# A change to a kernel

A Trainium2 kernel in raw Bass. Each change is traced through the code before it is run; then its result is given, and at the end why.

## The kernel

This version passes the check below. Parts that the changes do not touch are left out, as marked.

~~~python
import concourse.bass as bass
from concourse import mybir
from contextlib import ExitStack
def gnn_kernel(nc, a, out, stop=""):
    f32, i32, u32, bf16 = mybir.dt.float32, mybir.dt.int32, mybir.dt.uint32, mybir.dt.bfloat16
    ALU = mybir.AluOpType
    ACT = mybir.ActivationFunctionType
    AX = mybir.AxisListType
    P = 128
    N, D = a["x"].shape
    E = a["src"].shape[0]
    TYPES = a["L1_gnn_Wk"].shape[0]
    RELS, HEADS, DK, _ = a["L1_gnn_rel_att"].shape
    EPS = 1e-5
    WINDOWS = -(-N // P)
# ... lines 16 to 19 left out
    GROUP = 4
    SLOTS = 4
    ITER = GROUP * SLOTS
    STEPS = -(-(CHUNKS + WINDOWS - 1) // ITER) * ITER
    ITERS = STEPS // ITER
    TILES = -(-STEPS // P)
    TSTEPS = TILES * P
    FAR = 1 << 20
    BIG = 1e30
    RW = D + 1
    AW = D + HEADS
    BODY = 7
    assert WINDOWS % BODY == 0 and D == P and TSTEPS > STEPS and FAR > N + P
    WB = WINDOWS // BODY
    HALVES = ((0, 4), (4, 3))
    BLKS = P // HEADS
    BLK = STEPS * P // BLKS
# ... lines 37 to 39 left out
    sb = lambda name, shape, dt: top.enter_context(nc.sbuf_tensor(name, shape, dt))
    held = []
    def sem(name):
        held.append(nc.alloc_semaphore(name))
        return held[-1]
# ... lines 45 to 49 left out
    with top:
# ... lines 51 to 59 left out
        score_rows = dram("score_rows", (STEPS * HEADS, P), f32)
# ... lines 61 to 68 left out
        window_of = sb("window_of", [1, TSTEPS], i32)
        idx = sb("idx", [P, SLOTS, GROUP], u32)
        ring_mem = sb("ring_mem", [P, ITER * 2 * D], f32)
        onehot = sb("onehot", [P, 2, GROUP, P], f32)
        acc_mem = sb("acc_mem", [P, WINDOWS * AW], f32)
        wide_mem = sb("wide_mem", [P, max(2 * WINDOWS * D, BLK + 2)], f32)
        att_mem = sb("att_mem", [P, STEPS * HEADS], f32)
        reset = sb("reset", [P, BLK + 2], bf16)
        psum = top.enter_context(nc.psum_tensor("psum", [P, 4096], f32))
        def carver(region, start=0):
            at = [start]
            def carve(columns, rows=P):
                at[0] += columns
                assert at[0] <= region.shape[1]
                return region[0:rows, at[0] - columns:at[0]]
            return carve
        m_pool, m_act, m_pe, m_dve = (top.enter_context(nc.semaphore(f"waited_{e}"))
                                      for e in ("pool", "act", "pe", "dve"))
        acc = acc_mem[:, :].rearrange("p (w c) -> p w c", c=AW)
        xs = att_mem[:, 0:WINDOWS * D].rearrange("p (w d) -> p w d", d=D)
        hT = wide_mem[:, 0:WINDOWS * D].rearrange("p (w d) -> p w d", d=D)
        hrow = wide_mem[:, WINDOWS * D:2 * WINDOWS * D].rearrange("p (w d) -> p w d", d=D)
        sage_ring = ring_mem[:, 0:ITER * RW].rearrange("p (s c) -> p s c", c=RW)
        def bank(i, n=1):
            return psum[:, 512 * i:512 * (i + n)]
        def windows(array, first, n):
            return array[:, bass.ds(first, n), :].rearrange("p w d -> p (w d)")
# ... lines 96 to 101 stand in the diff
        limit = att_mem[:, 320:320 + WINDOWS - 1]
        turn = att_mem[:, 384:384 + WINDOWS - 1]
        below = att_mem[:, 448:448 + WINDOWS - 1]
        step_no = att_mem[:, 512:512 + TILES]
        win_no = att_mem[:, 544:544 + TILES]
        win_no_i = att_mem[:, 576:576 + TILES].bitcast(i32)
        win_base = att_mem[:, 608:608 + TILES]
        chunk_no = att_mem[:, 640:640 + TILES].bitcast(u32)
        compare = att_mem[:, 1024:1024 + TILES * (WINDOWS - 1)]
        edges_i = att_mem[:, 2048:2048 + TILES * 3 * P].rearrange("p (t a e) -> p t a e", a=3, e=P).bitcast(i32)
        dst_f = wide_mem[:, 0:TILES * P].rearrange("p (t e) -> p t e", e=P)
# ... lines 113 to 117 left out
        last_in, tabs, counted, chunk_ready = sem("last_in"), sem("tabs"), sem("counted"), sem("chunk_ready")
# ... lines 119 to 121 left out
        sources = (a["dst"], a["src"], a["edge_type_4"])
        with nc.Block() as block:
# ... lines 124 to 140 left out
            def _(sp):
                for n, source in enumerate(sources):
# ... lines 143 to 155 left out
                sp.wait_ge(tabs, 1)
                sp.dma_start(window_row.rearrange("(t p) -> p t", p=P), win_no_i,
# ... lines 158 to 164 left out
                sp.dma_start(window_of[:, :], window_row.rearrange("(a s) -> a s", a=1)).then_inc(window_in, 16)
                sp.wait_ge(window_in, 16)
            @block.vector
            def _(dve):
# ... lines 169 to 180 left out
                step(nc.vector.tensor_copy(last_dst, last_dst_i))
                c = compare.rearrange("p (w t) -> p w t", t=TILES)
                step(nc.vector.tensor_tensor(c, last_dst.unsqueeze(1).to_broadcast([P, WINDOWS - 1, TILES]),
                                             limit.unsqueeze(2).to_broadcast([P, WINDOWS - 1, TILES]), ALU.is_lt))
                step(nc.vector.tensor_reduce(below, c, AX.X, ALU.add))
                dve.wait_ge(counted, 1)
                step(nc.vector.scalar_tensor_tensor(turn, limit, 1.0 / P, bank(0)[:, 0:WINDOWS - 1],
                                                    ALU.mult, ALU.add))
                c = compare.rearrange("p (t w) -> p t w", t=TILES)
                step(nc.vector.tensor_tensor(c, turn.unsqueeze(1).to_broadcast([P, TILES, WINDOWS - 1]),
                                             step_no.unsqueeze(2).to_broadcast([P, TILES, WINDOWS - 1]), ALU.is_le))
# ... lines 192 to 198 stand in the diff
                nc.vector.tensor_copy(src_f, edges_i[:, :, 1, :])
                step(nc.vector.tensor_copy(st_f, edges_i[:, :, 2, :]))
                nc.vector.tensor_tensor(place_f, dst_f, win_base.unsqueeze(2).to_broadcast([P, TILES, P]),
                                        ALU.subtract)
                nc.vector.scalar_tensor_tensor(st_f, src_f, float(RELS), st_f, ALU.mult, ALU.add
                                               ).then_inc(tables_f, 1)
                for t in range(TILES):
                    for n, table in enumerate((place_T, src_T, srctype_T)):
                        j = 3 * t + n
                        dve.wait_ge(turned_over, j + 1)
# ... lines 209 to 211 left out
            def _(pe):
# ... lines 213 to 216 left out
                for t in range(TILES):
                    for n, table in enumerate((place_f, src_f, st_f)):
# ... lines 219 to 223 left out
        def norm_block(tag, table, x_source):
            carve = carver(att_mem, WINDOWS * D)
            mean, rstd = carve(WINDOWS), carve(WINDOWS)
            stage = carve(8 * P).rearrange("p (b c) -> p b c", b=2)
# ... lines 228 to 235 left out
            bc = lambda v: v.unsqueeze(2).to_broadcast([P, WINDOWS, D])
            with nc.Block() as block:
                @block.sync
                def _(sp):
                    if x_source is not None:
# ... lines 241 to 250 left out
                    sp.wait_ge(x_in, 32 if x_source is not None else 16)
                @block.vector
                def _(dve):
                    if x_source is not None:
                        nc.vector.memset(xs[:, WINDOWS - 1, :], 0.0).then_inc(x_zero, 1)
                        dve.wait_ge(x_in, 32)
                    nc.vector.tensor_reduce(mean, xs, AX.X, ALU.add).then_inc(chain, 1)
                    dve.wait_ge(chain, 1)
                    nc.vector.tensor_scalar(mean, mean, 1.0 / D, None, ALU.mult).then_inc(chain, 1)
# ... lines 260 to 262 left out
                    nc.vector.tensor_reduce(rstd, square, AX.X, ALU.add).then_inc(chain, 1)
                    dve.wait_ge(chain, 3)
                    nc.vector.tensor_scalar(rstd, rstd, 1.0 / D, EPS, ALU.mult, ALU.add
# ... lines 266 to 278 left out
                def _(act):
# ... lines 280 to 283 left out
                    with act.Fori(0, WB) as i:
                        for b, (first, n) in enumerate(HALVES):
                            after(act, hT_psum, i * 2 + b + 1, m_act)
                            nc.scalar.activation(windows(hT, i * BODY + first, n), bank(b)[:, 0:n * P], ACT.Copy
                                                 ).then_inc(hT_done, 1)
                @block.tensor
                def _(pe):
                    pe.wait_ge(h_done, 1)
                    pe.sem_inc(hT_done, 2)
                    with pe.Fori(0, WB) as i:
                        for b, (first, n) in enumerate(HALVES):
                            pe.wait_ge(hT_done, i * 2 + b + 1)
                            pe.wait_ge(staged, i * 2 + b + 1)
                            for j in range(n):
                                last = nc.tensor.transpose(bank(b)[:, j * P:(j + 1) * P],
                                                           stage[:, b, j * P:(j + 1) * P], ident[:, :])
                            last.then_inc(hT_psum, 1)
        def sage_edges(l):
            idx_ready, onehot_ready = sem(f"idx_ready{l}"), sem(f"onehot_ready{l}")
            gathered = [sem(f"gathered{l}_{h}") for h in range(SLOTS)]
            groups_summed, added = sem(f"groups_summed{l}"), sem(f"added{l}")
            part = lambda m: bank(2 * (m % 2), 2).rearrange("p (u c) -> p u c", c=2 * D)
            with nc.Block() as block:
                @block.scalar
                def _(act):
                    with act.Fori(0, ITERS) as k:
                        for h in range(SLOTS):
                            m = k * SLOTS + h
                            after(act, groups_summed, m + 1, m_act)
                            nc.scalar.activation(idx[:, h, :], src_T[:, bass.ds(m * GROUP, GROUP)], ACT.Copy
                                                 ).then_inc(idx_ready, 1)
                @block.gpsimd
                def _(pool):
                    with pool.Fori(0, ITERS) as k:
                        for h in range(SLOTS):
                            after(pool, idx_ready, k * SLOTS + h + 1, m_pool)
# ... lines 320 to 325 left out
                def _(pe):
                    pe.sem_inc(groups_summed, SLOTS)
                    with pe.Fori(0, ITERS) as k:
                        for h in range(SLOTS):
                            m = k * SLOTS + h
                            pe.wait_ge(onehot_ready, m + 1)
                            pe.wait_ge(added, m * GROUP + GROUP)
                            pe.wait_ge(gathered[h], (k + 1) * (16 * GROUP))
                            for u in range(GROUP):
                                last = nc.tensor.matmul(part(h)[:, u, 0:RW], onehot[:, h % 2, u, :],
                                                        sage_ring[:, h * GROUP + u, :], start=True, stop=True)
                            last.then_inc(groups_summed, 1)
                @block.vector
                def _(dve):
                    def make_onehot(m, h):
                        nc.vector.tensor_tensor(
                            onehot[:, h % 2, :, :],
                            place_T[:, bass.ds(m * GROUP, GROUP)].unsqueeze(2).to_broadcast([P, GROUP, P]),
                            iota_row[:, :].unsqueeze(1).to_broadcast([P, GROUP, P]),
                            ALU.is_equal).then_inc(onehot_ready, 1)
                    dve.sem_inc(added, 2 * GROUP - 1)
                    nc.vector.memset(acc_mem[:, :], 0.0).then_inc(added, 1)
                    make_onehot(0, 0)
                    with dve.Fori(0, ITERS) as k:
                        for h in range(SLOTS):
                            m = k * SLOTS + h
# ... lines 352 to 362 stand in the diff
        def sage_nodes(l, Wl, bl, Wr):
            last_layer = l == 2
            carve = carver(att_mem, WINDOWS * D)
            wl, wr, bcol, rdeg, meanT = carve(D), carve(D), carve(1), carve(WINDOWS), carve(BODY * D)
            stage = carve(8 * P).rearrange("p (b c) -> p b c", b=2)
            stage2 = carve(8 * P).rearrange("p (b c) -> p b c", b=2)
            w_in, chain = sem(f"w_in{l}"), sem(f"mean_chain{l}")
            staged, kept = sem(f"mean_staged{l}"), sem(f"kept{l}")
            mean_T, mean_c, conv, relu = sem(f"mean_T{l}"), sem(f"mean_c{l}"), sem(f"conv{l}"), sem(f"relu{l}")
            back, rows, stored = sem(f"back{l}"), sem(f"rows{l}"), sem(f"rows_stored{l}")
            rows_out = None if last_layer else sage_tab[l + 1].rearrange("(w p) d -> p w d", p=P)
            with nc.Block() as block:
                @block.sync
                def _(sp):
# ... lines 377 to 380 left out
                    if not last_layer:
                        with sp.Fori(0, WB) as i:
                            sp.wait_ge(rows, (i + 2) * 2)
                            sp.dma_start(rows_out[:, bass.ds(i * BODY, BODY), :],
                                         hrow[:, bass.ds(i * BODY, BODY), :]).then_inc(stored, 16)
                        sp.wait_ge(stored, 16 * WB)
                @block.vector
                def _(dve):
                    deg = acc[:, :, D:D + 1].rearrange("p w o -> p (w o)")
# ... lines 390 to 393 left out
                    with dve.Fori(0, WB) as i:
                        for b, (first, n) in enumerate(HALVES):
                            w = i * BODY + first
                            nc.vector.tensor_tensor(
                                stage[:, b, 0:n * P].rearrange("p (w d) -> p w d", d=D), acc[:, bass.ds(w, n), 0:D],
                                rdeg[:, bass.ds(w, n)].unsqueeze(2).to_broadcast([P, n, D]), ALU.mult
                            ).then_inc(staged, 1)
                        for b, (first, n) in enumerate(HALVES):
# ... lines 402 to 404 left out
                        for b, (first, n) in enumerate(HALVES):
                            dve.wait_ge(back, i * 2 + b + 1)
                            if last_layer:
                                row = windows(xs, i * BODY + first, n)
                                nc.vector.tensor_tensor(row, row, bank(4 + b)[:, 0:n * P], ALU.add
                                                        ).then_inc(rows, 1)
                            else:
                                nc.vector.tensor_copy(windows(hrow, i * BODY + first, n),
                                                      bank(4 + b)[:, 0:n * P]).then_inc(rows, 1)
                @block.scalar
                def _(act):
                    act.wait_ge(w_in, 48)
                    with act.Fori(0, WB) as i:
                        for b, (first, n) in enumerate(HALVES):
# ... lines 419 to 424 left out
                def _(pool):
                    pool.sem_inc(kept, 2)
                    with pool.Fori(0, WB) as i:
                        for b, (first, n) in enumerate(HALVES):
                            after(pool, relu, i * 2 + b + 1, m_pool)
                            nc.gpsimd.tensor_copy(windows(hT, i * BODY + first, n), stage2[:, b, 0:n * P]
                                                  ).then_inc(kept, 1)
                @block.tensor
                def _(pe):
                    pe.wait_ge(w_in, 48)
                    pe.sem_inc(rows, 2)
                    with pe.Fori(0, WB) as i:
                        for b, (first, n) in enumerate(HALVES):
                            pe.wait_ge(staged, i * 2 + b + 1)
                            for j in range(n):
                                last = nc.tensor.transpose(bank(b)[:, j * P:(j + 1) * P],
                                                           stage[:, b, j * P:(j + 1) * P], ident[:, :])
                            last.then_inc(mean_T, 1)
                        for b, (first, n) in enumerate(HALVES):
# ... lines 444 to 446 left out
                            nc.tensor.matmul(bank(2 + b)[:, 0:n * P], wr,
                                             windows(hT, i * BODY + first, n), start=False, stop=True
                                             ).then_inc(conv, 1)
                        for b, (first, n) in enumerate(HALVES):
                            pe.wait_ge(rows, i * 2 + b + 1)
                            pe.wait_ge(relu, i * 2 + b + 1)
                            for j in range(n):
                                last = nc.tensor.transpose(bank(4 + b)[:, j * P:(j + 1) * P],
                                                           stage2[:, b, j * P:(j + 1) * P], ident[:, :])
                            last.then_inc(back, 1)
# ... lines 457 to 459 left out
        if stop == "norm":
            return
        for l in range(3):
            sage_edges(l)
            sage_nodes(l, a[f"L0_gnn_Wl{l}"], a[f"L0_gnn_bl{l}"], a[f"L0_gnn_Wr{l}"])
            next_phase()
            if stop == f"sage{l}":
                return
        norm_block("b", hin_rows, None)
        next_phase()
# ... lines 470 to 476 stand in the diff
        carve = carver(att_mem)
        w_kqv = carve(9 * D).rearrange("p (n t o) -> p n t o", n=3, t=TYPES)
        b_kqv = carve(3 * D, TYPES).rearrange("p (n o) -> p n o", n=3)
        rotate = carve(2 * RELS * D).rearrange("p (n c) -> p n c", n=2)
        pri_bc = carve(RELS * HEADS)
        hT_typed = carve(2 * TYPES * 4 * P).rearrange("p (b t c) -> p b t c", b=2, t=TYPES)
        is_type = carve(2 * 4 * P, TYPES).rearrange("p (b c) -> p b c", b=2)
        kvT = carve(4 * 4 * P).rearrange("p (b n c) -> p b n c", b=2, n=2)
        kv_spare = carve(3 * RELS * 2 * D)
        kv_rows = [ring_mem[:, j * 1024:(j + 1) * 1024] if j < 4 else kv_spare[:, (j - 4) * 1024:(j - 3) * 1024]
                   for j in range(BODY)]
# ... lines 488 to 494 left out
        kv_stored = [sem(f"kv_stored{j}") for j in range(BODY)]
        kv_tab_w = kv_tab.rearrange("(w p r) c -> p w (r c)", p=P, r=RELS)
        with nc.Block() as block:
            @block.sync
            def _(sp):
                for n, name in enumerate(("k", "v", "q")):
# ... lines 501 to 507 left out
                for n, name in enumerate(("att", "msg")):
                    for hd in range(HEADS):
                        at = slice(hd * DK, (hd + 1) * DK)
                        sp.dma_start(rotate[at, n, :].rearrange("p (r f) -> p r f", r=RELS)[:, :, at],
                                     a[f"L1_gnn_rel_{name}"][:, hd, :, :].rearrange("r d f -> d r f")
                                     ).then_inc(bd_in, 16)
                with sp.Fori(0, WB) as i:
                    for j in range(BODY):
                        sp.wait_ge(k_copied, i * BODY + j + 3)
                        sp.wait_ge(v_copied, i * BODY + j + 3)
                        sp.dma_start(kv_tab_w[:, bass.ds(i * BODY + j, 1), :].rearrange("p w c -> p (w c)"),
                                     kv_rows[j]).then_inc(kv_stored[j], 16)
                        if j >= 3:
                            sp.wait_ge(kv_stored[j - 3], (i + 1) * 16)
                            sp.sem_inc(kv_free, 1)
                    for j in range(BODY - 3, BODY):
                        sp.wait_ge(kv_stored[j], (i + 1) * 16)
                        sp.sem_inc(kv_free, 1)
            @block.vector
            def _(dve):
# ... lines 528 to 532 left out
                dve.wait_ge(bd_in, 32 * HEADS)
                dve.wait_ge(w_in, 7 * 16)
                pri = rotate[:, 0, :].rearrange("p (g f) -> p g f", f=DK)
                nc.vector.scalar_tensor_tensor(pri, pri, SCALE, pri_bc.unsqueeze(2).to_broadcast(
                    [P, RELS * HEADS, DK]), ALU.mult, ALU.mult).then_inc(rotate_ready, 1)
                dve.wait_ge(types_f, 1)
                def type_halves(q, w, b, n):
                    dve.wait_ge(q_psum, q + 1)
                    for t in range(TYPES):
                        nc.vector.scalar_tensor_tensor(
                            hT_typed[:, b, t, 0:n * P], types_bc[:, bass.ds(w * P, n * P)], float(t),
                            windows(hT, w, n), ALU.is_equal, ALU.mult)
                    nc.vector.tensor_scalar(is_type[:, b, 0:n * P], types_bc[0:TYPES, bass.ds(w * P, n * P)],
                                            iota_col[0:TYPES, :], None, ALU.is_equal).then_inc(typed, 1)
                dve.sem_inc(q_psum, 2)
                dve.sem_inc(v_copied, 2)
                with dve.Fori(0, WB) as i:
                    for b, (first, n) in enumerate(HALVES):
                        type_halves(i * 2 + b, i * BODY + first, b, n)
                    for b, (first, n) in enumerate(HALVES):
                        q = i * 2 + b
# ... lines 554 to 560 stand in the diff
                            dve.wait_ge(kv_free, w + 1)
                            dve.wait_ge(kv_psum, w + 1)
                            nc.vector.tensor_copy(kv_rows[j].rearrange("p (r c) -> p r c", r=RELS)[:, :, D:2 * D],
                                                  bank(4 + 2 * (j % 2)).rearrange("p (r d) -> p r d", r=RELS)
                                                  ).then_inc(v_copied, 1)
            @block.scalar
            def _(act):
                act.sem_inc(kv_free, BODY)
                act.sem_inc(k_copied, 2)
                with act.Fori(0, WB) as i:
                    for b, (first, n) in enumerate(HALVES):
                        q = i * 2 + b
                        act.wait_ge(kvT_psum, q + 1)
                        nc.scalar.activation(kvT[:, b, 0, 0:n * P], bank(0)[:, 0:n * P], ACT.Copy
                                             ).then_inc(kT_copied, 1)
                        for j in range(first, first + n):
                            w = i * BODY + j
                            act.wait_ge(kv_free, w + 1)
                            act.wait_ge(kv_psum, w + 1)
                            nc.scalar.activation(kv_rows[j].rearrange("p (r c) -> p r c", r=RELS)[:, :, 0:D],
                                                 bank(3 + 2 * (j % 2)).rearrange("p (r d) -> p r d", r=RELS),
                                                 ACT.Copy).then_inc(k_copied, 1)
            @block.tensor
            def _(pe):
                pe.wait_ge(w_in, 7 * 16)
                pe.wait_ge(rotate_ready, 1)
                pe.sem_inc(q_copied, 1)
                with pe.Fori(0, WB) as i:
                    for b, (first, n) in enumerate(HALVES):
                        q = i * 2 + b
                        pe.wait_ge(typed, q + 1)
                        for m in range(2):
# ... lines 593 to 595 left out
                            last = nc.tensor.matmul(bank(m)[:, 0:n * P], b_kqv[:, m, :], is_type[:, b, 0:n * P],
                                                    start=False, stop=True)
                        last.then_inc(kvT_psum, 1)
                        pe.wait_ge(q_copied, q + 1)
                        for j in range(n):
                            at = slice(j * P, (j + 1) * P)
                            for t in range(TYPES):
                                nc.tensor.matmul(bank(2)[:, at], hT_typed[:, b, t, at], w_kqv[:, 2, t, :],
                                                 start=(t == 0), stop=False)
                            last = nc.tensor.matmul(bank(2)[:, at], is_type[:, b, at], b_kqv[:, 2, :],
                                                    start=False, stop=True)
                        last.then_inc(q_psum, 1)
                        pe.wait_ge(kT_copied, q + 1)
                        pe.wait_ge(vT_copied, q + 1)
                        for j in range(first, first + n):
                            w = i * BODY + j
                            at = slice((j - first) * P, (j - first + 1) * P)
                            pe.wait_ge(k_copied, w + (2 if j == 0 else 1))
                            pe.wait_ge(v_copied, w + (2 if j == 0 else 1))
                            nc.tensor.matmul(bank(3 + 2 * (j % 2)), kvT[:, b, 0, at], rotate[:, 0, :],
                                             start=True, stop=True)
                            nc.tensor.matmul(bank(4 + 2 * (j % 2)), kvT[:, b, 1, at], rotate[:, 1, :],
# ... lines 618 to 621 left out
        carve = carver(wide_mem)
        placeT_bc = carve(SLOTS * GROUP * P).rearrange("p (h c) -> p h c", h=SLOTS)
        onehotT = carve(2 * GROUP * P).rearrange("p (b c) -> p b c", b=2)
        products = carve(2 * GROUP * P).rearrange("p (b c) -> p b c", b=2)
        GH = GROUP * HEADS
# ... lines 627 to 632 left out
        with nc.Block() as block:
            @block.sync
            def _(sp):
                def load_places(m, h):
                    sp.dma_start(placeT_bc[:, h, :], places[bass.ds(m * (GROUP * P), GROUP * P)].partition_broadcast(P)
                                 ).then_inc(place_in[h], 16)
                sp.sem_inc(v_saved, SLOTS)
                load_places(0, 0)
                load_places(1, 1)
                with sp.Fori(0, ITERS) as k:
                    for h in range(SLOTS):
# ... lines 644 to 647 left out
                        sp.dma_start(v_rows[:, bass.ds(m * GROUP, GROUP), :],
                                     kv_ring[:, h * GROUP:(h + 1) * GROUP, D:2 * D]).then_inc(v_stored, 16)
                        sp.wait_ge(v_stored, (m + 1) * 16)
                        sp.sem_inc(v_saved, 1)
                for h in range(2):
                    sp.wait_ge(place_in[h], 16 * (ITERS + 1))
            @block.scalar
            def _(act):
                with act.Fori(0, ITERS) as k:
                    for h in range(SLOTS):
                        m = k * SLOTS + h
                        act.wait_ge(v_saved, m + 1)
                        after(act, scored, m + 1, m_act)
                        nc.scalar.activation(idx[:, h, :], srctype_T[:, bass.ds(m * GROUP, GROUP)], ACT.Copy
                                             ).then_inc(idx_ready, 1)
            @block.gpsimd
            def _(pool):
                with pool.Fori(0, ITERS) as k:
                    for h in range(SLOTS):
                        after(pool, idx_ready, k * SLOTS + h + 1, m_pool)
                        for u in range(GROUP):
                            nc.gpsimd.indirect_dma_start(
                                kv_ring[:, h * GROUP + u, :], None, kv_tab,
                                bass.IndirectOffsetOnAxis(ap=idx[:, h, u:u + 1], axis=0)
                            ).then_inc(gathered[h], 16)
            @block.tensor
            def _(pe):
                with pe.Fori(0, ITERS) as k:
                    for h in range(SLOTS):
# ... lines 677 to 688 stand in the diff
                def make_onehotT(h, count):
                    dve.wait_ge(place_in[h % SLOTS], count)
                    nc.vector.tensor_scalar(onehotT[:, h % 2, :], placeT_bc[:, h % SLOTS, :], iota_col[:, :], None,
                                            ALU.is_equal).then_inc(onehotT_ready, 1)
                dve.sem_inc(onehotT_ready, 2)
                dve.sem_inc(q_ready, 1)
                dve.sem_inc(scored, SLOTS)
                make_onehotT(0, 16)
                with dve.Fori(0, ITERS) as k:
                    for h in range(SLOTS):
                        m = k * SLOTS + h
# ... lines 700 to 703 left out
                        nc.vector.tensor_tensor(
                            products[:, h % 2, :].rearrange("p (u d) -> p u d", d=D),
                            bank(h % 2).rearrange("p (u d) -> p u d", d=D),
                            kv_ring[:, h * GROUP:(h + 1) * GROUP, 0:D], ALU.mult).then_inc(multiplied, 1)
                        after(dve, multiplied, m + 1, m_dve)
                        nc.vector.tensor_reduce(att_mem[:, bass.ds(m * GH, GH)],
                                                products[:, h % 2, :].rearrange("p (g f) -> p g f", f=DK), AX.X,
                                                ALU.add).then_inc(scored, 1)
# ... lines 712 to 716 left out
        with nc.Block() as block:
            @block.sync
            def _(sp):
                for hd in range(HEADS):
# ... lines 721 to 723 left out
            def _(dve):
                dve.wait_ge(flow_in, 16 * HEADS)
# ... lines 726 to 728 left out
                nc.vector.tensor_scalar(reset[:, 0:BLK + 1], reset[:, 0:BLK + 1], -BIG, None, ALU.mult
                                        ).then_inc(shut, 1)
        BATCH = 4
        SB = P // HEADS
        NB = STEPS // SB
        BB = 5
# ... lines 735 to 737 left out
        scores = att_mem[:, :]
# ... lines 739 to 745 left out
        with nc.Block() as block:
            @block.vector
            def _(dve):
# ... lines 749 to 751 left out
                nc.vector.scalar_tensor_tensor(outside, places_T, float(P), outside, ALU.is_lt, ALU.mult
                                               ).then_inc(v_chain, 1)
                dve.wait_ge(v_chain, 2)
                nc.vector.tensor_scalar(outside, outside, BIG, -BIG, ALU.mult, ALU.add).then_inc(v_chain, 1)
                dve.wait_ge(v_chain, 3)
                s3 = scores.rearrange("p (s h) -> p s h", h=HEADS)
                nc.vector.tensor_tensor(s3, s3, outside.unsqueeze(2).to_broadcast([P, STEPS, HEADS]), ALU.add
                                        ).then_inc(v_chain, 1)
                dve.wait_ge(v_chain, 4)
                def stage_batch(block0, b, n, count):
                    dve.wait_ge(sT_psum, count)
                    nc.vector.tensor_copy(stages[:, b, 0:n * P], scores[:, bass.ds(block0 * P, n * P)]
                                          ).then_inc(staged, 1)
                dve.sem_inc(sT_psum, BB)
# ... lines 766 to 770 left out
            def _(pe):
                def turn_batch(b, n, count):
                    pe.wait_ge(sT_copied, count)
                    pe.wait_ge(staged, count)
                    for j in range(n):
                        last = nc.tensor.transpose(bank(b)[:, j * P:(j + 1) * P], stages[:, b, j * P:(j + 1) * P],
                                                   ident[:, :])
                    last.then_inc(sT_psum, 1)
                pe.sem_inc(sT_copied, BB)
# ... lines 780 to 794 left out
            def _(sp):
                for n in range(LOOPS + 1):
                    first, last = n * BATCH * BB, min((n + 1) * BATCH * BB, NB)
# ... lines 798 to 809 left out
        with nc.Block() as block:
            @block.sync
            def _(sp):
# ... lines 813 to 836 left out
                sp.wait_ge(maxima_stored, 16 * HEADS)
            @block.vector
            def _(dve):
                nc.vector.tensor_reduce(open_through[:, 0:1], reset[:, 0:BLK], AX.X, ALU.min)
                nc.vector.tensor_reduce(open_through[:, 1:2], reset[:, 1:BLK + 1], AX.X, ALU.min)
                dve.wait_ge(loaded, 16 * HEADS)
                for way in range(2):
# ... lines 844 to 846 left out
                    last = wide[:, 0:1] if way else wide[:, BLK - 1:BLK]
                    nc.vector.tensor_tensor_scan(run, shut_at, run, -BIG, ALU.add, ALU.max).then_inc(scan, 1)
                    dve.wait_ge(scan, 3 * way + 1)
                    nc.vector.tensor_copy(ends[:, way:way + 1], last).then_inc(scan, 1)
# ... lines 851 to 854 left out
                    nc.vector.tensor_tensor_scan(out_cols[:, back], row_open[:, 0:BLKS][:, back],
                                                 row_end[:, 0:BLKS][:, back], -BIG, ALU.add, ALU.max
                                                 ).then_inc(carried, 1)
                    dve.wait_ge(in_col, 16 * (way + 1))
                    nc.vector.tensor_tensor_scan(run, shut_at, run, carry_in[:, way:way + 1], ALU.add, ALU.max
# ... lines 860 to 864 left out
        with nc.Block() as block:
            @block.sync
            def _(sp):
                def load_batch(block0, b, n, count):
                    sp.wait_ge(stage_used, count)
                    sp.dma_start(stages[:, b, 0:n * P].rearrange("q (b e) -> q b e", e=P),
                                 score_blocks[:, bass.ds(block0, n), :]).then_inc(max_in[b], 16)
                sp.sem_inc(stage_used, BB)
                with sp.Fori(0, LOOPS) as i:
# ... lines 874 to 877 left out
            def _(pe):
                def turn_batch(b, n, count, arrived):
                    pe.wait_ge(shifted_s, count)
                    pe.wait_ge(max_in[b], arrived)
                    for j in range(n):
                        last = nc.tensor.transpose(bank(b)[:, j * P:(j + 1) * P], stages[:, b, j * P:(j + 1) * P],
                                                   ident[:, :])
                    last.then_inc(stage_used, 1)
                with pe.Fori(0, LOOPS) as i:
# ... lines 887 to 890 left out
            def _(dve):
                def shift_batch(block0, b, n, count):
                    at = scores[:, bass.ds(block0 * P, n * P)]
                    dve.wait_ge(stage_used, count + BB)
                    nc.vector.tensor_tensor(at, at, bank(b)[:, 0:n * P], ALU.subtract).then_inc(shifted_s, 1)
                dve.sem_inc(shifted_s, BB)
                with dve.Fori(0, LOOPS) as i:
# ... lines 898 to 901 left out
            def _(act):
                def exp_batch(block0, n, count):
                    at = scores[:, bass.ds(block0 * P, n * P)]
                    after(act, shifted_s, count + BB, m_act)
                    nc.scalar.activation(at, at, ACT.Exp).then_inc(weighed, 1)
                with act.Fori(0, LOOPS) as i:
                    for block0, b, n in batches(i):
                        exp_batch(block0, n, i * BB + b + 1)
                exp_batch(NB - LEFT, LEFT, LOOPS * BB + 1)
        next_phase()
        if stop == "weights":
            return
# ... lines 914 to 923 stand in the diff
                with sp.Fori(0, ITERS) as k:
                    for h in range(SLOTS):
                        m = k * SLOTS + h
                        sp.wait_ge(v_used, m + 1)
                        sp.dma_start(v_in_mem[:, h, :, :], v_rows[:, bass.ds(m * GROUP, GROUP), :]
# ... lines 929 to 954 stand in the diff
                with pe.Fori(0, ITERS) as k:
# ... lines 956 to 966 stand in the diff
            def _(dve):
                def make_onehot(m, h):
                    nc.vector.tensor_tensor(
                        onehot[:, h % 2, :, :],
# ... lines 971 to 991 stand in the diff
        types_f32 = att_mem[:, 0:WINDOWS * P]
        types_int = types_f32.bitcast(i32)
        x1 = wide_mem[:, 0:WINDOWS * D].rearrange("p (w d) -> p w d", d=D)
        res = wide_mem[:, WINDOWS * D:2 * WINDOWS * D].rearrange("p (w d) -> p w d", d=D)
        carve = carver(att_mem, WINDOWS * P)
        w_a = carve(TYPES * D).rearrange("p (t o) -> p t o", t=TYPES)
        b_a = carve(D, TYPES)
        gain_shift = carve(2 * D, TYPES)
        gate_of_type = carve(TYPES)
        type_col = carve(WINDOWS)
        gate, keep, mean2, rstd2, spare_col = (carve(WINDOWS) for _ in range(5))
        rden = carve(WINDOWS * HEADS).rearrange("p (w h) -> p w h", h=HEADS)
        normal = carve(2 * 4 * P).rearrange("p (b c) -> p b c", b=2)
        carve = carver(ring_mem)
        gelu = onehot[:, :, :, :].rearrange("p b u c -> p b (u c)")
        g_typed = carve(TYPES * 4 * P).rearrange("p (t c) -> p t c", t=TYPES)
        is_type2 = carve(2 * 4 * P, TYPES).rearrange("p (b c) -> p b c", b=2)
        gated = carve(4 * P)
# ... lines 1010 to 1014 left out
        with nc.Block() as block:
# ... lines 1016 to 1034 left out
            def _(dve):
# ... lines 1036 to 1042 left out
                step(nc.vector.tensor_scalar(rden, acc[:, :, D:AW], 1e-16, None, ALU.add))
# ... lines 1044 to 1051 left out
                for t in range(TYPES):
                    step(nc.vector.tensor_scalar(spare_col, type_col, float(t), gate_of_type[:, t:t + 1],
                                                 ALU.is_equal, ALU.mult))
                    step(nc.vector.tensor_tensor(gate, gate, spare_col, ALU.add))
                step(nc.vector.tensor_scalar(keep, gate, -1.0, 1.0, ALU.mult, ALU.add))
                dve.wait_ge(rows_in, 32)
                step(nc.vector.tensor_tensor(res, res, keep.unsqueeze(2).to_broadcast([P, WINDOWS, D]), ALU.mult))
                with dve.Fori(0, WB) as i:
                    for b, (first, n) in enumerate(HALVES):
                        w = i * BODY + first
                        nc.vector.tensor_tensor(
# ... lines 1063 to 1065 left out
                            ALU.mult).then_inc(normed, 1)
# ... lines 1067 to 1096 left out
            def _(pe):
                pe.wait_ge(w_in, 5 * 16)
                pe.sem_inc(products_ready, 1)
                with pe.Fori(0, WB) as i:
                    for b, (first, n) in enumerate(HALVES):
                        pe.wait_ge(gelued, i * 2 + b + 1)
                        for j in range(n):
                            last = nc.tensor.transpose(bank(b)[:, j * P:(j + 1) * P], gelu[:, b, j * P:(j + 1) * P],
                                                       ident[:, :])
                        last.then_inc(gT, 1)
                    for b, (first, n) in enumerate(HALVES):
                        q = i * 2 + b
                        pe.wait_ge(g_typed_ready, q + 1)
                        for j in range(n):
                            at = slice(j * P, (j + 1) * P)
# ... lines 1112 to 1114 left out
                            last = nc.tensor.matmul(bank(2 + b)[:, at], is_type2[:, b, at], b_a,
                                                    start=False, stop=True)
                        last.then_inc(products_ready, 1)
# ... lines 1118 to 1124 left out
        with nc.Block() as block:
            @block.vector
            def _(dve):
# ... lines 1128 to 1138 left out
                with dve.Fori(0, WB) as i:
                    for b, (first, n) in enumerate(HALVES):
# ... lines 1141 to 1145 left out
                        rows = centred[:, bass.ds(w, n), :]
                        nc.vector.tensor_tensor(rows, rows, rstd2[:, bass.ds(w, n)].unsqueeze(2).to_broadcast(
                            [P, n, D]), ALU.mult).then_inc(piece, 1)
# ... lines 1149 to 1151 left out
                        nc.vector.tensor_tensor(flat, flat, bank(2 * b)[:, 0:n * P], ALU.mult).then_inc(piece, 1)
# ... lines 1153 to 1156 left out
                        nc.vector.tensor_tensor(flat, flat, windows(x1, w, n), ALU.add).then_inc(done, 1)
# ... lines 1158 to 1164 left out
            def _(pe):
                pe.sem_inc(affine, 2)
                pe.sem_inc(done, 2)
                with pe.Fori(0, WB) as i:
                    for b, (first, n) in enumerate(HALVES):
# ... lines 1170 to 1172 left out
                        for j in range(n):
                            at = slice(j * P, (j + 1) * P)
                            for c in range(2):
                                last = nc.tensor.matmul(bank(2 * b + c)[:, at], is_type2[:, b, at],
                                                        gain_shift[:, c * D:(c + 1) * D], start=True, stop=True)
                        last.then_inc(affine, 1)
# ... lines 1179 to 1206 left out
~~~

## The check

Each version is built for the chip and then run in the instruction-level simulator with its race detector on. The run must end, and the outputs must be finite and agree with the reference within bounds. A version can fail by a data race, a semaphore race, a deadlock, NaN or inf, wrong values, a read of memory that it has not written, or a refusal by the build. The simulator fills memory that was never written with NaN and refuses most reads of bytes that still belong to an earlier tile.

## Change 1, to the kernel above

~~~diff
--- before.py
+++ after.py
@@ -96,6 +96,12 @@
         def after(eng, semaphore, value, mark):
             eng.wait_ge(semaphore, value)
             eng.sem_inc(mark, 1)
+        def load_rows(eng, m):
+            _, values = nc.values_load_multi_w_load_instructions(
+                window_of[0:1, bass.ds(m * GROUP, GROUP)], engines=(eng.engine,), min_val=0,
+                max_val=(WINDOWS - 1) * AW,
+                skip_runtime_bounds_check_because="a window is a count of WINDOWS - 1 comparisons, whatever dst is")
+            return values
         pads = att_mem[:, 0:2 * P].bitcast(i32)
         last_dst_i = att_mem[:, 256:256 + TILES].bitcast(i32)
         last_dst = att_mem[:, 288:288 + TILES]
@@ -192,7 +198,7 @@
                 step(nc.vector.tensor_reduce(win_no, c, AX.X, ALU.add))
                 step(nc.vector.tensor_tensor(chunk_no, step_no, win_no, ALU.subtract))
                 nc.vector.tensor_scalar(win_base, win_no, float(P), None, ALU.mult).then_inc(chunk_ready, 1)
-                nc.vector.tensor_copy(win_no_i, win_no).then_inc(tabs, 1)
+                nc.vector.tensor_scalar(win_no_i, win_no, float(AW), None, ALU.mult).then_inc(tabs, 1)
                 dve.wait_ge(chunk_ready, 1)
                 dve.wait_ge(edges_in, 16 * TILES)
                 nc.vector.tensor_copy(dst_f, edges_i[:, :, 0, :])
@@ -352,11 +358,9 @@
                             dve.wait_ge(groups_summed, m + SLOTS)
                             make_onehot(m + 1, h + 1)
                             dve.wait_ge(groups_summed, m + 1 + SLOTS)
-                            for u in range(GROUP):
+                            for u, at in enumerate(load_rows(dve, m)):
                                 s = m * GROUP + u
-                                w = nc.vector.value_load(window_of[0:1, bass.ds(s, 1)], min_val=0,
-                                                         max_val=WINDOWS - 1)
-                                row = acc_mem[:, bass.ds(w * AW, RW)]
+                                row = acc_mem[:, bass.ds(at, RW)]
                                 dve.wait_ge(added, s + 2 * GROUP)
                                 nc.vector.tensor_tensor(row, row, part(h)[:, u, 0:RW], ALU.add
                                                         ).then_inc(added, 1)
@@ -470,7 +474,7 @@
         if stop == "norm2":
             return
         SCALE = float(DK) ** -0.5
-        q_all = acc_mem[:, 0:WINDOWS * D].rearrange("p (w d) -> p w d", d=D)
+        q_all = acc[:, :, 0:D]
         kv_ring = ring_mem[:, :].rearrange("p (s c) -> p s c", c=2 * D)
         types_bc = hrow.rearrange("p w d -> p (w d)")
         types_bi = types_bc.bitcast(i32)
@@ -554,7 +558,8 @@
                         dve.wait_ge(kvT_psum, q + 1)
                         nc.vector.tensor_copy(kvT[:, b, 1, 0:n * P], bank(1)[:, 0:n * P]).then_inc(vT_copied, 1)
                         dve.wait_ge(q_psum, q + 3)
-                        nc.vector.tensor_copy(windows(q_all, i * BODY + first, n), bank(2)[:, 0:n * P]
+                        nc.vector.tensor_copy(q_all[:, bass.ds(i * BODY + first, n), :],
+                                              bank(2)[:, 0:n * P].rearrange("p (w d) -> p w d", d=D)
                                               ).then_inc(q_copied, 1)
                         for j in range(first, first + n):
                             w = i * BODY + j
@@ -677,12 +682,10 @@
                         m = k * SLOTS + h
                         pe.wait_ge(scored, m + SLOTS - 1)
                         pe.wait_ge(onehotT_ready, m + 3)
-                        for u in range(GROUP):
-                            w = nc.tensor.value_load(window_of[0:1, bass.ds(m * GROUP + u, 1)], min_val=0,
-                                                     max_val=WINDOWS - 1)
+                        for u, row in enumerate(load_rows(pe, m)):
                             last = nc.tensor.matmul(bank(h % 2)[:, u * P:(u + 1) * P],
                                                     onehotT[:, h % 2, u * P:(u + 1) * P],
-                                                    acc_mem[:, bass.ds(w * D, D)], start=True, stop=True)
+                                                    acc_mem[:, bass.ds(row, D)], start=True, stop=True)
                         last.then_inc(q_ready, 1)
             @block.vector
             def _(dve):
@@ -914,10 +917,14 @@
         carve = carver(wide_mem)
         v_in_mem = carve(SLOTS * GROUP * D).rearrange("p (h u d) -> p h u d", h=SLOTS, u=GROUP)
         weighted = carve(2 * GROUP * AW).rearrange("p (b u c) -> p b u c", b=2, u=GROUP)
+        acc_odd = carve(WINDOWS * AW)
         v_in = [sem(f"v_in{h}") for h in range(SLOTS)]
         v_used, values_ready, weights_ready = sem("v_used"), sem("values_ready"), sem("weights_ready")
-        onehot_ready, groups_summed, added = sem("onehot_ready_v"), sem("groups_summed_v"), sem("added_v")
-        part = lambda h: bank(2 * (h % 2), 2).rearrange("p (u c) -> p u c", c=2 * D)
+        onehot_ready, groups_summed = sem("onehot_ready_v"), sem("groups_summed_v")
+        added_even, added_odd, joined = sem("added_even"), sem("added_odd"), sem("joined")
+        PER = GROUP // 2
+        part = lambda h, u: bank(2 * (h % 2) + u % 2)[:, u // 2 * 2 * D:u // 2 * 2 * D + AW]
+        weights = lambda m: att_mem[:, bass.ds(m * GH, GH)].rearrange("p (u h) -> p u h", h=HEADS)
         with nc.Block() as block:
             @block.sync
             def _(sp):
@@ -929,26 +936,39 @@
                                      ).then_inc(v_in[h], 16)
             @block.gpsimd
             def _(pool):
-                pool.sem_inc(v_used, SLOTS)
-                with pool.Fori(0, ITERS) as k:
+                def multiply(m, h, loads):
+                    after(pool, groups_summed, m + 1, m_pool)
+                    after(pool, v_in[h % SLOTS], loads * 16, m_pool)
+                    nc.gpsimd.tensor_tensor(
+                        weighted[:, h % 2, :, 0:D].rearrange("p u (h f) -> p u h f", f=DK),
+                        v_in_mem[:, h % SLOTS, :, :].rearrange("p u (h f) -> p u h f", f=DK),
+                        weights(m).unsqueeze(3).to_broadcast([P, GROUP, HEADS, DK]), ALU.mult).then_inc(v_used, 1)
+                def iteration(k, more):
                     for h in range(SLOTS):
                         m = k * SLOTS + h
-                        after(pool, groups_summed, m + 1, m_pool)
-                        after(pool, v_in[h], (k + 1) * 16, m_pool)
-                        w = att_mem[:, bass.ds(m * GH, GH)].rearrange("p (u h) -> p u h", h=HEADS)
-                        nc.gpsimd.tensor_tensor(
-                            weighted[:, h % 2, :, 0:D].rearrange("p u (h f) -> p u h f", f=DK),
-                            v_in_mem[:, h, :, :].rearrange("p u (h f) -> p u h f", f=DK),
-                            w.unsqueeze(3).to_broadcast([P, GROUP, HEADS, DK]), ALU.mult).then_inc(v_used, 1)
+                        if h + 1 < SLOTS or more:
+                            multiply(m + 1, h + 1, k + 1 + (h + 1) // SLOTS)
+                        rows = load_rows(pool, m)
+                        after(pool, groups_summed, m + 3, m_pool)
+                        for j, u in enumerate(range(1, GROUP, 2)):
+                            row = acc_odd[:, bass.ds(rows[u], AW)]
+                            after(pool, added_odd, m * PER + j + 2 * PER, m_pool)
+                            nc.gpsimd.tensor_tensor(row, row, part(h, u), ALU.add).then_inc(added_odd, 1)
+                pool.sem_inc(v_used, SLOTS)
+                pool.sem_inc(added_odd, 2 * PER - 1)
+                nc.gpsimd.memset(acc_odd, 0.0).then_inc(added_odd, 1)
+                multiply(0, 0, 1)
+                with pool.Fori(0, ITERS - 1) as k:
+                    iteration(k, True)
+                iteration(ITERS - 1, False)
             @block.scalar
             def _(act):
                 with act.Fori(0, ITERS) as k:
                     for h in range(SLOTS):
                         m = k * SLOTS + h
                         after(act, groups_summed, m + 1, m_act)
-                        nc.scalar.activation(weighted[:, h % 2, :, D:AW],
-                                             att_mem[:, bass.ds(m * GH, GH)].rearrange("p (u h) -> p u h", h=HEADS),
-                                             ACT.Copy).then_inc(weights_ready, 1)
+                        nc.scalar.activation(weighted[:, h % 2, :, D:AW], weights(m), ACT.Copy
+                                             ).then_inc(weights_ready, 1)
             @block.tensor
             def _(pe):
                 pe.sem_inc(groups_summed, 2)
@@ -956,11 +976,12 @@
                     for h in range(SLOTS):
                         m = k * SLOTS + h
                         pe.wait_ge(onehot_ready, m + 1)
-                        pe.wait_ge(added, m * GROUP + GROUP)
+                        pe.wait_ge(added_even, m * PER + PER)
+                        pe.wait_ge(added_odd, m * PER + PER)
                         pe.wait_ge(weights_ready, m + 1)
                         pe.wait_ge(v_used, m + 1 + SLOTS)
                         for u in range(GROUP):
-                            last = nc.tensor.matmul(part(h)[:, u, 0:AW], onehot[:, h % 2, u, :],
+                            last = nc.tensor.matmul(part(h, u), onehot[:, h % 2, u, :],
                                                     weighted[:, h % 2, u, :], start=True, stop=True)
                         last.then_inc(groups_summed, 1)
             @block.vector
@@ -971,21 +992,23 @@
                         place_T[:, bass.ds(m * GROUP, GROUP)].unsqueeze(2).to_broadcast([P, GROUP, P]),
                         iota_row[:, :].unsqueeze(1).to_broadcast([P, GROUP, P]),
                         ALU.is_equal).then_inc(onehot_ready, 1)
-                dve.sem_inc(added, 2 * GROUP - 1)
-                nc.vector.memset(acc_mem[:, :], 0.0).then_inc(added, 1)
+                dve.sem_inc(added_even, 2 * PER - 1)
+                nc.vector.memset(acc_mem[:, :], 0.0).then_inc(added_even, 1)
                 make_onehot(0, 0)
                 with dve.Fori(0, ITERS) as k:
                     for h in range(SLOTS):
                         m = k * SLOTS + h
                         dve.wait_ge(groups_summed, m + 2)
                         make_onehot(m + 1, h + 1)
+                        rows = load_rows(dve, m)
                         dve.wait_ge(groups_summed, m + 3)
-                        for u in range(GROUP):
-                            s = m * GROUP + u
-                            w = nc.vector.value_load(window_of[0:1, bass.ds(s, 1)], min_val=0, max_val=WINDOWS - 1)
-                            row = acc_mem[:, bass.ds(w * AW, AW)]
-                            dve.wait_ge(added, s + 2 * GROUP)
-                            nc.vector.tensor_tensor(row, row, part(h)[:, u, 0:AW], ALU.add).then_inc(added, 1)
+                        for j, u in enumerate(range(0, GROUP, 2)):
+                            row = acc_mem[:, bass.ds(rows[u], AW)]
+                            dve.wait_ge(added_even, m * PER + j + 2 * PER)
+                            nc.vector.tensor_tensor(row, row, part(h, u), ALU.add).then_inc(added_even, 1)
+                dve.wait_ge(added_odd, ITERS * SLOTS * PER + 2 * PER)
+                dve.wait_ge(added_even, ITERS * SLOTS * PER + 2 * PER)
+                nc.vector.tensor_tensor(acc_mem[:, :], acc_mem[:, :], acc_odd, ALU.add).then_inc(joined, 1)
         next_phase()
         if stop == "sums":
             return
~~~

### Trace

1. The diff in order.
 - New `load_rows(eng, m)`: loads GROUP = 4 entries of `window_of` into registers of one engine, bounds 0 to `(WINDOWS - 1) * AW`.
 - `win_no_i` becomes `win_no * AW`, so `window_of` holds column offsets.
 - `sage_edges` on the Vector engine: the row is `acc_mem[:, bass.ds(at, RW)]`.
 - `q_all` becomes `acc[:, :, 0:D]`, with pitch AW instead of D.
 - The q copy from `bank(2)` writes `[P, n, D]` into it.
 - The score matmul takes its moving operand at `bass.ds(row, D)`.
 - Value phase: `acc_odd` in `wide_mem`; semaphores `added_even`, `added_odd`, `joined`; `part(h, u)` in banks 0 to 3.
 - Pool: `multiply` one group ahead, a memset of `acc_odd`, and adds of odd `u` from `part(h, u)`.
 - ScalarE: the same activation through `weights(m)`.
 - PE: waits on both added semaphores and writes `part(h, u)`.
 - DVE: even `u` only, then a join of `acc_odd` into `acc_mem`.

2. Are all readers of `window_of` converted to the scaled unit? The old readers are the loads in `sage_edges`, the score phase and the value phase. All three now use `load_rows`. For window 1 the table holds AW. The sage row starts at AW, as `w * AW` did. The score row starts at AW, and `q_all` window 1 also starts at AW because `acc` has pitch `c=AW`. The largest offset plus AW equals `WINDOWS * AW`, the width of `acc_mem`. The product is a small integer, exact in fp32. `chunk_no` and `win_base` still come from the unscaled `win_no`. The units agree.

3. Does the q copy keep its shape? The source `bank(2)[:, 0:n * P]` viewed as `(w d)` with D = 128 gives `[P, n, 128]`, and the destination slice is `[P, n, 128]`. For n = 4 that is 512 fp32, one bank. PE reads 128 contiguous columns starting at w*AW, which the copy wrote. Legal and written.

4. The PSUM layout of the value phase: h = 0, u = 0 is bank 0 columns 0 to AW; u = 1 is bank 1 columns 0 to AW; u = 2 is bank 0 from 256; u = 3 is bank 1 from 256. h = 1 gives banks 2 and 3. AW is D + HEADS; the `2 * D` = 256 pitch holds it when HEADS is at most 128, and 256 + AW stays within 512 columns. Two outputs in one bank both use `start=True, stop=True`. Nothing accumulates across instructions, so a cleared written bit loses no data.

5. Could PE overwrite a bank pair before its readers finish? `added_even` starts at 2*PER - 1 = 3 and the memset makes 4. DVE waits 4, 5 for m = 0 and 6, 7 for m = 1. PE waits `m * PER + PER`: 2 at m = 0, 4 at m = 1, 6 at m = 2. The value 6 needs both even adds of m = 0, which used the same banks. For a middle m = 5, PE waits 12 = 4 + 8, the adds of m = 0 to 3, and m = 3 is the last user of that parity. `added_odd` has the same numbers on Pool. The even and odd sets sit in different banks, so DVE and Pool do not meet in one. The counting closes at `pe.wait_ge(added_odd, m * PER + PER)`.

6. Does Pool's look-ahead deadlock? `groups_summed` starts at 2. `multiply(0, 0, 1)` needs 1 and one load. At m = 0, `multiply(1, 1, 1)` needs `groups_summed` >= 2, already met, and `v_in[1]` >= 16. Then Pool waits for 3, which the matmuls of group 0 give; those need `v_used` >= 1 + SLOTS = 5, met by SLOTS plus the first multiply. At m = 1, `multiply(2)` needs 3, so group 0 is done with `weighted` slot 0. At h = 3 the call has h = 4, `v_in[0]` and loads k + 2, the next trip's load. The SP load for m = 4 needs `v_used` >= 5, met after multiply 0. In `iteration(ITERS - 1, False)` the last h issues no multiply, so multiplies total ITERS * SLOTS. No cycle appears.

7. The join: odd increments end at 4 + ITERS*SLOTS*PER, and DVE waits for exactly `ITERS * SLOTS * PER + 2 * PER`, that is 2*PER = 4 added. Even is the same. The join therefore follows every add, and `acc_odd` was fully memset by `nc.gpsimd.memset(acc_odd, 0.0)`.

8. Space: `acc_odd` adds WINDOWS*AW to 2048 + 8*AW columns of `wide_mem`, which has at least 256*WINDOWS. The carver asserts the bound. HEADS and N are not printed, so the total cannot be formed. With a HEADS of 4 it would fit from about 26 windows upward. This stays open and is not needed for the finding below.

9. Operand legality on each engine. Pool's multiply reads `v_in_mem` and `att_mem` and writes `weighted`, all SBUF. The Pool memset is SBUF. The Pool add is
 `nc.gpsimd.tensor_tensor(row, row, part(h, u), ALU.add)`.
 Here `row` is a slice of `acc_odd`, in SBUF. The second input is `part(h, u)`, which is `bank(2 * (h % 2) + u % 2)[...]`, and `bank` returns `psum[:, 512 * i:512 * (i + n)]`, from `nc.psum_tensor`. Is there any SBUF copy between? None: the operand is passed directly. The Trainium skill, in "PSUM — Partial Sum Buffer", states that GpSimd has no PSUM ports and that any GpSimd op with a PSUM operand fails the back end's verifier. In the shown part of the kernel, the Pool instructions (`indirect_dma_start`, `tensor_copy` from `stage2` to `hT`, the value multiply) touch only SBUF and DRAM. This add is the new and illegal one. It is emitted for u = 1 and u = 3 of every h, in the loop body and in the last iteration, so it stands in the program on every build.

10. The remaining places. The DVE add has one PSUM input and one SBUF input, which is legal. The join has two SBUF inputs starting at partition 0. ScalarE still copies `att_mem` into `weighted` columns D to AW, disjoint from Pool's columns 0 to D. `weights(m)` uses `GH`, defined earlier. `values_ready` was already there.

11. Weighing: the offset rescaling, semaphore counts and bank layout hold by the printed lines. The Pool add with a PSUM input is certain and is met when the kernel is built, before any simulated schedule could show another fault. A refusal over the unformed space total would carry the same letter. The forecast is that the build rejects the GpSimd instruction that reads PSUM.

Verdict before the run: the build refuses it (chance of passing: 3 in 100).

### Result

The version was refused by the build.

~~~text
ValueError: I-4508 (InstTensorTensor): ins[1], tensor 'psum', is in PSUM, which the Pool engine (nc.gpsimd) cannot read or write, and the compiler refuses it. Issue this instruction on nc.vector or nc.scalar, or give it a tensor in SBUF
  line 1227, in kernel: gnn_kernel(nc, args, out)
  line 937, in gnn_kernel: @block.gpsimd
  line 962, in _: iteration(k, True)
  line 956, in iteration: nc.gpsimd.tensor_tensor(row, row, part(h, u), ALU.add).then_inc(added_odd, 1)
~~~

## Trying a fix

Step 9 found this fault: `ins[1]` in `psum` at line 956 is `part(h, u)` of the Pool add, emitted through `iteration(k, True)`. A repair must supply those sums in SBUF; ScalarE can copy the odd bank, so the Pool adds stay.

~~~diff
--- before.py
+++ after.py
@@ -924,4 +924,5 @@
         added_even, added_odd, joined = sem("added_even"), sem("added_odd"), sem("joined")
         PER = GROUP // 2
+        odd_sums = carver(ring_mem)(2 * PER * AW).rearrange("p (b u c) -> p b u c", b=2, u=PER)
         part = lambda h, u: bank(2 * (h % 2) + u % 2)[:, u // 2 * 2 * D:u // 2 * 2 * D + AW]
         weights = lambda m: att_mem[:, bass.ds(m * GH, GH)].rearrange("p (u h) -> p u h", h=HEADS)
@@ -950,9 +951,10 @@
                             multiply(m + 1, h + 1, k + 1 + (h + 1) // SLOTS)
                         rows = load_rows(pool, m)
-                        after(pool, groups_summed, m + 3, m_pool)
+                        after(pool, values_ready, m + 1, m_pool)
                         for j, u in enumerate(range(1, GROUP, 2)):
                             row = acc_odd[:, bass.ds(rows[u], AW)]
                             after(pool, added_odd, m * PER + j + 2 * PER, m_pool)
-                            nc.gpsimd.tensor_tensor(row, row, part(h, u), ALU.add).then_inc(added_odd, 1)
+                            nc.gpsimd.tensor_tensor(row, row, odd_sums[:, h % 2, j, :], ALU.add
+                                                    ).then_inc(added_odd, 1)
                 pool.sem_inc(v_used, SLOTS)
                 pool.sem_inc(added_odd, 2 * PER - 1)
@@ -970,4 +972,9 @@
                         nc.scalar.activation(weighted[:, h % 2, :, D:AW], weights(m), ACT.Copy
                                              ).then_inc(weights_ready, 1)
+                        after(act, groups_summed, m + 3, m_act)
+                        nc.scalar.activation(
+                            odd_sums[:, h % 2, :, :],
+                            bank(2 * (h % 2) + 1).rearrange("p (u c) -> p u c", c=2 * D)[:, :, 0:AW],
+                            ACT.Copy).then_inc(values_ready, 1)
             @block.tensor
             def _(pe):
~~~

Pool now reads only SBUF. The copy for m waits for `groups_summed` at m + 3; that matmul already waited for `added_odd` at m * PER + PER, so the adds of m - 2 have left the slot. The buffer takes 4 * AW of the 4096 columns of `ring_mem`, which no printed line of this phase uses. ScalarE supplies the weights of m before it waits for the sums of m, so no cycle arises. A fault hidden behind the refusal, such as Pool's register loads, is the main risk. Chance of passing: 82 in 100.

The patched version passed the check.

The run confirms that the refusal is gone and that the values and order hold in the check; the patched version was not run on a chip. The patch cures the fault. Supplying the sums in SBUF is not the only repair: the odd adds could also go back to VectorE, as the message allows, but then Pool would no longer do them. The patch gives up an overlap: ScalarE copies the weights of m + 1 only after the sums of m, so PE cannot start the next group earlier. Copying those weights one group ahead, as `multiply` does, would mend that. The forecast's risk, Pool's register loads, did not show.

## Why change 1 failed

The PSUM page of the Trainium skill gives the deciding rule: GpSimd can neither read nor write PSUM, and a GpSimd operation with a PSUM operand is refused. Before the change every add from `part` stood on `nc.vector`, which may take one input from PSUM, and the value phase gave Pool only a multiply over `weighted`, `v_in_mem` and `att_mem`, all in SBUF.

On a chip. The build refuses this version, so no program exists and nothing reaches a chip.

The trace in hindsight. Step 9 decided it. Steps 5 and 7 hold when recounted: `added_even` reaches 4 after the memset, PE waits for 2, 4, 6, and for 12 at m = 5; the join waits for every add. Step 8 left the space total open because HEADS and N are not printed. The result settles it: the `carve` assertion for `acc_odd` runs before the refused line and did not fire. The patched version takes its copy buffer from `ring_mem` and leaves that total as it was. The rescaled offsets and the new `q_all` pitch stand unchanged in it.

To carry over. When a change puts an instruction on Pool, follow every operand, the output too, through helpers such as `part` and `bank`, to its allocation. If one is in PSUM, leave the instruction on an engine that can access PSUM, or give Pool a tensor in SBUF instead. For an input that means a copy to SBUF by ScalarE or VectorE, with waits, direct or through another engine, covering both the bank and the copy's slot.
